# A change to a kernel

A Trainium2 kernel in raw Bass. Each change is traced through the code before it is run; then its result is given, and at the end why.

## The inputs

From the reference program:

~~~python
kernel_name = 'mk_flamingo_gated_d1_seqx_r2_ee2f4d'
~~~

The reference program's inputs, by name, type and shape:

~~~text
x: float32 [2, 2048, 512]
ctx_1024: float32 [2, 77, 512]
g_xattn: float32 [1]
g_ffn: float32 [1]
L0_xattn_Wq: float32 [512, 512]
L0_xattn_bq: float32 [512]
L0_xattn_Wk: float32 [512, 512]
L0_xattn_bk: float32 [512]
L0_xattn_Wv: float32 [512, 512]
L0_xattn_bv: float32 [512]
L0_xattn_Wo: float32 [512, 512]
L0_xattn_bo: float32 [512]
L0_ffn_w1: float32 [2048, 512]
L0_ffn_b1: float32 [2048]
L0_ffn_w2: float32 [512, 2048]
L0_ffn_b2: float32 [512]
~~~

## The kernel

This version passes the check below. Parts that the changes do not touch are left out, as marked.

~~~python
from contextlib import ExitStack
import concourse.bass as bass
from concourse import mybir
F32 = mybir.dt.float32
F32R = mybir.dt.float32r
BF16 = mybir.dt.bfloat16
INT8 = mybir.dt.int8
ALU = mybir.AluOpType
ACT = mybir.ActivationFunctionType
AX = mybir.AxisListType
P = 128
D = 512
KD = D // P
HEADS = 16
DK = D // HEADS
B = 2
S = 2048
NK = 77
F = 2048
MF = F // P
CH = 512
TT = CH // P
NT = B * S // P
NC = B * S // CH
# ... lines 25 to 27 left out
MQ = 4
# ... lines 29 to 32 left out
MAGIC = 1.5 * 2.0**23
# ... lines 34 to 37 left out
def idle_turns(nc, sh, bank, n):
    for _ in range(n):
        nc.tensor.transpose(sh.ps[:, bank, 0:P], sh.ident[:], sh.ident[:])
def program(nc, x, x_t, ctx_t, wq_t, wk_t, wv_t, wo_t, bq, bk, bv, bo, w1_t, b1, w2_t, b2, g_xattn, g_ffn,
            eye, group_ones, out):
    with ExitStack() as whole:
        def keep(name, shape, dt=F32):
            return whole.enter_context(nc.sbuf_tensor(name, shape, dt))
        def sem(name):
            return whole.enter_context(nc.semaphore(name))
        sh = Shared()
        sh.x1 = keep("x1", [P, NT, D])
        sh.w1_i8 = keep("w1_i8", [P, KD, F], INT8)
        sh.ident = keep("ident", [P, P])
        sh.b1 = keep("b1_sb", [P, MF])
        sh.gate = keep("gate", [P, 2])
        sh.mean2 = keep("mean2", [P, NT])
        sh.rstd2 = keep("rstd2", [P, NT])
        sh.amax2 = keep("amax2", [P, NT])
        sh.sw1 = keep("sw1", [P, 1])
        sh.sw2 = keep("sw2", [P, 1])
        sh.x1_out = sem("x1_out")
        sh.h_in = [[sem(f"h_in{s}_{q}") for q in range(MF // MQ)] for s in range(2)]
        sh.h_in_kept = [[sem(f"h_in_kept{s}_{q}") for q in range(MF // MQ)] for s in range(2)]
        sh.x1_in = [sem(f"x1_in{s}") for s in range(2)]
        sh.ps = whole.enter_context(nc.psum_tensor("ps", [P, 8, 512], F32))
        sh.x1_dram = nc.dram_tensor("x1_dram", [NC, P, TT, D], F32, kind="Internal").ap()
        sh.h_dram = nc.dram_tensor("h_dram", [NC - KEPT, P, MF, CH], F32, kind="Internal").ap()
        with ExitStack() as early:
            sh.w1_q = early.enter_context(nc.sbuf_tensor("w1_q", [P, KD, F], BF16))
        with ExitStack() as attn:
            def sb(name, shape, dt=F32):
                return attn.enter_context(nc.sbuf_tensor(name, shape, dt))
            sh.wq_hi = sb("wq_hi", [P, KD, D], F32R)
            sh.wq_lo = sb("wq_lo", [P, KD, D], F32R)
            sh.wo_hi = sb("wo_hi", [P, KD, D], F32R)
            sh.wo_lo = sb("wo_lo", [P, KD, D], F32R)
# ... lines 75 to 77 left out
            sh.v = sb("v", [P, B, D])
            sh.bq = sb("bq_sb", [P, KD])
            sh.bo_gate = sb("bo_gate", [P, D])
            sh.pick = sb("pick", [P, GROUPS], F32R)
            sh.ones_g = sb("ones_g", [P, GROUPS, DK])
            sh.prob = sb("prob", [P, SLOTS, 2 * CH])
            attention(nc, sem, sh, x, x_t, ctx_t, wq_t, wk_t, wv_t, wo_t, bq, bk, bv, bo, w1_t, b1, g_xattn,
                      g_ffn, eye, group_ones)
        with ExitStack() as mlp:
            sh.h_q0 = mlp.enter_context(nc.sbuf_tensor("h_q0", [P, MF, CH], BF16))
            sh.w2_q = mlp.enter_context(nc.sbuf_tensor("w2_q", [P, MF, D], BF16))
# ... lines 89 to 95 stand in the diff
              eye, group_ones):
    ps, x1, prob, v = sh.ps, sh.x1, sh.prob, sh.v
    k_hi, k_lo, wq_hi, wq_lo, wo_hi, wo_lo = sh.k_hi, sh.k_lo, sh.wq_hi, sh.wq_lo, sh.wo_hi, sh.wo_lo
    x_v = x.rearrange("(c t p) d -> c p t d", p=P, t=TT)
    xt_v = x_t.rearrange("(k p) (c n) -> k c p n", p=P, n=CH)
    LAST = NC - 1
    with ExitStack() as own:
        def sb(name, shape, dt=F32):
            return own.enter_context(nc.sbuf_tensor(name, shape, dt))
# ... lines 105 to 110 left out
        xr = sb("xr", [P, 2, D])
        row = sb("row", [P, CH])
        xt_hi = sb("xt_hi", [P, KD, CH], F32R)
        xt_lo = sb("xt_lo", [P, KD, CH], F32R)
        q_hi = sb("q_hi", [P, KD, CH], F32R)
        q_lo = sb("q_lo", [P, KD, CH], F32R)
        neg_max = sb("neg_max", [P, TT, P])
        neg_max_t = sb("neg_max_t", [P, CH], F32R)
        c_sb = sb("c_sb", [P, GROUPS, CH])
        c_hi = sb("c_hi", [P, GROUPS, CH], F32R)
        c_lo = sb("c_lo", [P, GROUPS, CH], F32R)
        rsum = sb("rsum", [P, CH])
        rsum_g = sb("rsum_g", [P, CH])
# ... lines 124 to 128 left out
        cen = sb("cen", [P, D])
# ... lines 130 to 135 left out
        W1_T = NT - KD * F // D
# ... lines 137 to 140 left out
        w1_raw = flat_x1[:, W1_T * D:].rearrange("p (k f) -> p k f", k=KD)
        ctx_sb = flat_c[:, 0:KD * B * NK].rearrange("p (k n) -> p k n", k=KD)
        k_t = flat_c[:, 2 * CH:2 * CH + GROUPS * B * NK].rearrange("p (m n) -> p m n", m=GROUPS)
# ... lines 144 to 233 left out
        def batch(c):
            return c // (NC // B)
# ... lines 236 to 260 left out
        with nc.Block() as block:
            @block.sync
            def _(sp):
# ... lines 264 to 273 left out
                def load_xt(n, k):
                    if n >= 2 and k < 2:
                        sp.wait_ge(xt_lo_on, KD * (n - 1 - (n == AHEAD + 1)) + k + 3)
                    elif k >= 2:
# ... lines 278 to 296 left out
                sp.dma_start(bv_sb[:], as_row(bv).to_broadcast([P, D])).then_inc(v_in, 16)
# ... lines 298 to 302 left out
                sp.dma_start(sh.bo_gate[:], as_row(bo).to_broadcast([P, D])).then_inc(wo_in, 16)
# ... lines 304 to 316 left out
                for i in range(1, NC):
                    n = i + 1
                    if AHEAD < n < NC:
# ... lines 320 to 323 left out
                    if W1_T // TT <= i + 2 < NC:
# ... lines 325 to 331 left out
            def _(pe):
                def row_turn(n):
# ... lines 334 to 336 left out
                    elif n == 1:
# ... lines 338 to 378 left out
                def project_q(c, m):
# ... lines 380 to 383 left out
                    elif c >= 2:
                        pe.wait_ge(x1_on, TT * (c - 2) + m + 1)
                    elif m == 0:
# ... lines 387 to 410 left out
                def transpose_max(c):
# ... lines 412 to 414 left out
                    elif c < LAST:
# ... lines 416 to 421 left out
                def scores_by_key(c, g):
# ... lines 423 to 427 left out
                    for k, q in ((k_hi, q_hi), (k_hi, q_lo), (k_lo, q_hi)):
                        for r in range(4):
                            rows = slice(DK * r, DK * (r + 1))
# ... lines 431 to 434 left out
                    for r in range(4):
                        rows = slice(DK * r, DK * (r + 1))
# ... lines 437 to 440 left out
                def values(c, g):
# ... lines 442 to 446 left out
                    for r in range(4):
                        h = 4 * g + r
                        mm = nc.tensor.matmul(ps[DK * r:DK * (r + 1), BC, :], v[:, batch(c), h * DK:(h + 1) * DK],
                                              prob[:, (h // 2) % SLOTS, (h % 2) * CH:(h % 2 + 1) * CH],
                                              start=True, stop=True)
                    mm.then_inc(av_mm, 1)
                def sums(c, g):
                    if g == 0:
                        pe.wait_ge(rsum_on, c)
                    for r in range(4):
                        h = 4 * g + r
                        mm = nc.tensor.matmul(ps[DK * r:DK * (r + 1), BS, :], sh.ones_g[:, g, :],
                                              prob[:, (h // 2) % SLOTS, (h % 2) * CH:(h % 2 + 1) * CH],
# ... lines 460 to 495 left out
                def project_k(m):
                    pe.wait_ge(k_in, 80)
                    bank, at = divmod(m, 3)
                    for k in range(KD):
                        mm = nc.tensor.matmul(ps[:, bank, at * B * NK:(at + 1) * B * NK], wk_raw[:, k, m * P:(m + 1) * P],
# ... lines 501 to 538 left out
                def step(i):
# ... lines 540 to 600 left out
                def last_steps():
# ... lines 602 to 610 left out
                    pe.wait_ge(c_on, GROUPS * NC)
# ... lines 612 to 625 left out
                idle_turns(nc, sh, BS, 10)
                first_step()
                pe.wait_ge(w_lo_on, KD)
                for i in range(1, NC):
                    step(i)
                last_steps()
            @block.scalar
            def _(act):
                def split_k(b):
                    if b:
                        act.wait_ge(s_mm, PAIRS * (NC // B))
                        act.wait_ge(k_split, b)
                        act.wait_ge(k_kept, 1)
                        src = sh.k_t1[:, :, :]
                    else:
                        act.wait_ge(k_biased, GROUPS)
                        act.wait_ge(k_zeroed, 1)
                        src = k_t[:, :, 0:NK]
                    for r in range(4):
                        hi = k_hi[DK * r:DK * (r + 1), :, :].rearrange("p (g r) n -> p g r n", r=4)[:, :, r, :]
                        nc.scalar.copy(hi, src[DK * r:DK * (r + 1)]).then_inc(k_split_hi, 1)
# ... lines 647 to 700 left out
                def c_high(c, g):
                    act.wait_ge(cn_on, GROUPS * c + g + 1)
                    if c == LAST:
                        act.wait_ge(q_mm, KD * NC)
                    elif c:
# ... lines 706 to 713 left out
                def round_w1(k):
                    act.wait_ge(w1max_on, KD + 3)
                    nc.scalar.activation(w1_raw[:, k, :], w1_raw[:, k, :], ACT.Copy, bias=MAGIC,
# ... lines 717 to 751 left out
                def step(i):
                    n = i + 1
                    older, nxt = i >= 2, n < NC
# ... lines 755 to 802 left out
                def last_steps():
                    c_copy(LAST, GROUPS - 1)
                    act.wait_ge(sum_mm, GROUPS * NC)
# ... lines 806 to 831 left out
                for i in range(1, NC):
                    step(i)
                last_steps()
            @block.vector
            def _(dve):
# ... lines 837 to 860 left out
                def q_scale(c, m):
# ... lines 862 to 864 left out
                    nc.vector.tensor_tensor(bank, bank, row[:], ALU.mult).then_inc(q_scaled, 1)
                def q_low(c, m):
                    dve.wait_ge(q_hi_on, KD * c + m + 1)
                    nc.vector.scalar_tensor_tensor(q_lo[:, m, :], ps[:, q_bank(c, m), :],
                                                   sh.bq[:, m:m + 1], q_hi[:, m, :].bitcast(F32), ALU.add,
                                                   ALU.subtract).then_inc(q_lo_on, 1)
                def add_bv(b):
                    dve.wait_ge(v_mm, b + 1)
                    nc.vector.tensor_tensor(v[0:NK, b, :], ps[0:NK, W0 + b, :], bv_sb[0:NK, :], ALU.add
# ... lines 874 to 881 left out
                def divide(c, g):
# ... lines 883 to 889 left out
                    nc.vector.tensor_tensor(c_sb[:, g, :], c_sb[:, g, :], rsum_g[:], ALU.mult).then_inc(cn_on, 1)
# ... lines 891 to 894 left out
                def half_reciprocals(c, s):
                    cols = slice(s * CH // 2, (s + 1) * CH // 2)
# ... lines 897 to 899 left out
                    nc.vector.reciprocal(rsum[:, cols], ps[:, BS, cols]).then_inc((rsum_first_on, rsum_on)[s], 1)
# ... lines 901 to 904 left out
                def last_divide(g):
                    dve.wait_ge(c_on, GROUPS * LAST + g + 1)
                    dve.wait_ge(last_row_mm, g + 1)
                    nc.vector.tensor_tensor(c_sb[:, g, :], c_sb[:, g, :], ps[:, g, :], ALU.mult).then_inc(cn_on, 1)
                def residual(c, t):
# ... lines 910 to 912 left out
                    nc.vector.scalar_tensor_tensor(x1[:, n_, :], ps[:, out_bank(c, t), :], sh.gate[:, 0:1], x1[:, n_, :],
                                                   ALU.mult, ALU.add).then_inc(x1_on, 1)
# ... lines 915 to 949 left out
                def w1_scale():
# ... lines 951 to 953 left out
                    nc.vector.tensor_scalar(sh.sw1[:], wmax[:, 1:2], MIN_RANGE, 1.0 / QP, ALU.max,
                                            ALU.mult).then_inc(sw1_on, 1)
                    dve.wait_ge(sw1_on, 1)
                    nc.vector.reciprocal(wmax[:, 2:3], sh.sw1[:]).then_inc(w1max_on, 1)
                def first_step():
# ... lines 959 to 973 left out
                    nc.vector.tensor_scalar(sh.bo_gate[:], sh.bo_gate[:], sh.gate[:, 0:1], None,
                                            ALU.mult).then_inc(bog_on, 1)
# ... lines 976 to 981 left out
                def step(i):
# ... lines 983 to 1005 left out
                    elif i == AHEAD - 1:
# ... lines 1007 to 1011 left out
                    elif i == AHEAD - 1:
# ... lines 1013 to 1022 left out
                    if i + 2 < NC:
# ... lines 1024 to 1057 left out
                for r in range(4):
                    q = slice(DK * r, DK * (r + 1))
# ... lines 1060 to 1074 left out
                for m in range(GROUPS):
                    bank, at = divmod(m, 3)
                    nc.vector.tensor_scalar(k_t[:, m, :], ps[:, bank, at * B * NK:(at + 1) * B * NK], bk_sb[:, m:m + 1], float(DK) ** -0.5,
                                            ALU.add, ALU.mult).then_inc(k_biased, 1)
                first_step()
                for i in range(1, NC):
                    step(i)
                last_steps()
            @block.gpsimd
            def _(pool):
                def rstd_1(c):
                    pool.wait_ge(ln1_aggr, TT * c + TT)
                    nc.gpsimd.tensor_scalar(ve1[:], mv1[:, :, 1], EPS, 1.0, ALU.add, ALU.mult).then_inc(ln1_ve, 1)
# ... lines 1088 to 1095 left out
                def rstd_2(c):
                    cols = slice(c * TT, (c + 1) * TT)
                    pool.wait_ge(ln2_aggr, TT * c + TT)
                    nc.gpsimd.tensor_tensor(ve2[:], mv2[:, :, 1], eps_t[:], ALU.add).then_inc(ln2_ve, 1)
                    nc.gpsimd.tensor_copy(sh.mean2[:, cols], mv2[:, :, 0]).then_inc(ln2_mean, 1)
                    pool.wait_ge(ln2_ve, c + 1)
                    nc.gpsimd.tensor_tensor(sh.rstd2[:, cols], ve2[:], minus_half[:], ALU.pow).then_inc(ln2_rstd, 1)
                def normalize2(c):
                    cols = slice(c * TT, (c + 1) * TT)
                    pool.wait_ge(ln2_rstd, c + 1)
                    pool.wait_ge(ln2_mean, c + 1)
                    nc.gpsimd.tensor_scalar(neg_mean[:], sh.mean2[:, cols], -1.0, 0.0, ALU.mult,
                                            ALU.add).then_inc(normal_on, 1)
# ... lines 1109 to 1111 left out
                    for t in range(TT):
                        xa = x1[:, TT * c + t, :]
                        nc.gpsimd.tensor_scalar(xa, xa, neg_mean[:, t:t + 1], sh.rstd2[:, TT * c + t:TT * c + t + 1],
                                                ALU.add, ALU.mult).then_inc(normal_on, 1)
# ... lines 1116 to 1120 left out
                def narrow_w1(k):
# ... lines 1122 to 1124 left out
                    nc.gpsimd.tensor_scalar(sh.w1_i8[:, k, :], w1_raw[:, k, :], -MAGIC, 1.0, ALU.add,
                                            ALU.mult).then_inc(w1_narrow, 1)
                def add_bias(c, t):
# ... lines 1128 to 1131 left out
                    nc.gpsimd.tensor_tensor(xa, xa, sh.bo_gate[:], ALU.add).then_inc(xg_on, 1)
                def split_k(b):
                    if b:
                        pool.wait_ge(w1_narrow, 3)
                        pool.wait_ge(s_mm, PAIRS * (NC // B))
                    src = sh.k_t1[:, :, :] if b else k_t[:, :, 0:NK]
                    for r in range(4):
                        pool.wait_ge(k_split_hi, 4 * b + r + 1)
                        q = slice(DK * r, DK * (r + 1))
                        hi = k_hi[q, :, :].bitcast(F32).rearrange("p (g r) n -> p g r n", r=4)[:, :, r, :]
                        last = nc.gpsimd.tensor_tensor(k_lo[q, :, :], src[q], hi, ALU.subtract)
                    last.then_inc(k_split, 1)
# ... lines 1144 to 1166 left out
                def step(i):
                    n = i + 1
                    nxt = n < NC
                    if batch(i) != batch(i - 1):
                        split_k(batch(i))
                    if i == 2:
                        narrow_w1(0)
                    if nxt and i >= 2:
                        for t in range(TT):
                            add_bias(n, t)
                    if i in (LAST - 2, LAST - 1):
                        normalize2(i - (LAST - 2))
                    if nxt:
                        for k in range(KD if n == AHEAD else 2):
                            xt_low(n, k)
                    else:
                        pool.wait_ge(q_mm, KD * NC)
                        for k in range(KD):
                            nc.gpsimd.tensor_copy(sh.w1_q[:, k, :], sh.w1_i8[:, k, :])
                    for g in range(GROUPS):
                        c_low(i - 1, g)
                    if i >= 2:
                        rstd_2(i - 2)
                    if nxt and n != AHEAD:
                        xt_low(n, 2)
                        xt_low(n, 3)
                    if i == 1:
                        for t in range(TT):
                            add_bias(n, t)
                    if n + 1 < NC:
                        rstd_1(n + 1)
                    if 2 <= i <= KD:
                        narrow_w1(i - 1)
# ... lines 1200 to 1204 left out
                nc.gpsimd.memset(mean_w[:], 1.0 / D).then_inc(mean_w_on, 1)
# ... lines 1206 to 1214 left out
                for i in range(1, NC):
                    step(i)
                last_steps()
def hidden(nc, sem, sh, w2_t, b2):
    ps, x1, hmax, x1_out = sh.ps, sh.x1, sh.hmax, sh.x1_out
    NJ = NC // 2
    PT = 2 * TT
# ... lines 1222 to 1226 left out
    h_kept = x1[:, :, :].rearrange("p t d -> p (t d)").rearrange("p (m n) -> p m n", m=MF)
    with ExitStack() as own:
        def sb(name, shape, dt=F32):
            return own.enter_context(nc.sbuf_tensor(name, shape, dt))
        xq_t = sh.h_sb[:, 1].rearrange("p q m n -> p (q m n)").bitcast(BF16).rearrange(
            "p (c k n) -> p c k n", c=NC, k=KD)
        w1_q = sh.w1_q
        w2_raw = sh.h_sb[:, 0].rearrange("p q m n -> p (q m) n")
        h_ring = sh.xo[:, :, :, :].rearrange("p s t d -> p (s t d)").rearrange("p (r n) -> p r n", r=RING)
        ident_b = sb("ident_b", [P, P], BF16)
        y = sb("y", [P, YS, D])
        xq = sb("xq", [P, YS, D], BF16)
        w2m = sb("w2m", [P, MF])
        xmax = sb("xmax", [P, NT])
        sc = sb("sc", [P, 8])
        rs2 = sb("rs2", [P, NT])
# ... lines 1243 to 1257 left out
        words_on = sem("words_on")
        h_mm = sem("h_mm")
        h_on = sem("h_on")
        hmax_on = sem("hmax_on")
        h_out = [sem(f"h_out{s}") for s in range(RING)]
        w2max_on = sem("w2max_on")
        w2max_mm = sem("w2max_mm")
        w2_rounded = sem("w2_rounded")
        w2_done = sem("w2_done")
# ... lines 1267 to 1274 stand in the diff
            return (scaled_dve, BY_DVE.index(u) + 1) if u in BY_DVE else (scaled_act, u + 1 - sum(v < u for v in BY_DVE))
        def rounded_value(u):
            return ROUNDED.index(u) + 1
        def first_bank(m):
            return (4, 6, 0)[m] if m < 3 else 2 * (m % 2)
        with nc.Block() as block:
            @block.sync
            def _(sp):
                w2_v = w2_t.rearrange("(m p) d -> p m d", p=P)
                def store_h(j, m):
                    sp.wait_ge(h_on, MF * j + m + 1)
                    if not isinstance(j, int):
                        apart(sp)
                    pair = slice(2 * j, 2 * j + 2) if isinstance(j, int) else bass.ds(2 * j, 2)
# ... lines 1289 to 1297 left out
                sp.dma_start(sh.b2[:], b2.rearrange("(o d) -> o d", o=1).to_broadcast([P, D])).then_inc(b2_in, 16)
                with sp.Fori(1, NJ - KEPT // 2) as j:
                    for m in range(MF):
                        store_h(j, m)
                sp.wait_ge(x1_out, 16 * NC)
                sp.wait_ge(b2_in, 16)
                for s in range(RING):
                    sp.wait_ge(h_out[s], 16 * (NJ - KEPT // 2) * (MF // RING))
                sp.wait_ge(hmax_on, MF * (NJ - 1))
                for s in range(2):
                    sp.dma_start(sh.xo[:, s, :, :], sh.x1_dram[NC - KEPT + s]).then_inc(sh.x1_in[s], 16)
                sp.wait_ge(h_mm, MF * (NJ - 1))
                for q in range(NJ - 1):
                    sp.dma_start(sh.h_sb[:, 1, q, :, :], sh.h_dram[1][:, q * MQ:(q + 1) * MQ, :]
                                 ).then_inc(sh.h_in[1][q], 16)
                for q in range(MF // MQ):
                    sp.wait_ge(w2_done, q + 1)
                    sp.dma_start(sh.h_sb[:, 0, q, :, :], sh.h_dram[0][:, q * MQ:(q + 1) * MQ, :]
                                 ).then_inc(sh.h_in[0][q], 16)
            @block.tensor
            def _(pe):
                def transposes(n, u):
                    pe.wait_ge(xq_on, n - PT + 1)
                    if isinstance(n, int) and n == PT:
                        pe.wait_ge(ident_b_on, 1)
                        pe.wait_ge(h_on, 1)
                    if not isinstance(n, int) or n >= PT + 2:
                        pe.wait_ge(xqt_on, n - PT - 1)
                    bank = ps[:, T0 if u % 2 == 0 else T1, 0:256].bitcast(BF16)
                    for k in range(KD):
# ... lines 1328 to 1349 stand in the diff
                                                  xq_t[:, one(2 * j + s), k, :], start=(k == 0),
                                                  stop=(k == KD - 1))
                            if by_half and k == KD - 1 and s == 0:
                                mm.then_inc(h_mm, 1)
                        mm.then_inc(h_mm, 1)
                        if last and m == 1:
                            pe.wait_ge(w2max_on, MF + 1)
                            nc.tensor.transpose(ps[:, TW, 0:P], sc[:, 5:6].to_broadcast([P, P]),
                                                sh.ident[:]).then_inc(w2max_mm, 1)
                        if m in T_AT and not last:
                            transposes(PT * (j + 1) + T_AT.index(m), T_AT.index(m))
                idle_turns(nc, sh, TX, 4)
                pe.wait_ge(xmax_on, 2)
                nc.tensor.transpose(ps[:, TX, 0:P], sc[:, 0:1].to_broadcast([P, P]), sh.ident[:]).then_inc(xmax_mm, 1)
                pe.wait_ge(xmax_on, 3)
                for k in range(KD):
                    mm = nc.tensor.transpose(turned(PT - 1)[:, k * P:(k + 1) * P], x1[:, PT - 1, k * P:(k + 1) * P],
# ... lines 1367 to 1377 stand in the diff
                with pe.Fori(1, NJ - 1) as j:
                    step(j, False, False)
                step(NJ - 1, False, True)
                idle_turns(nc, sh, 6, 16)
            @block.scalar
            def _(act):
                def transposed(j, u):
                    act.wait_ge(xqt_mm, PT * (j - 1) + u + 1)
                    dst = xq_t[:, one(2 * j + u // TT), :, (u % TT) * P:(u % TT + 1) * P]
                    if not isinstance(j, int):
                        dst = dst.rearrange("p o k n -> p (o k) n")
                    bank = ps[:, T0 if u % 2 == 0 else T1, 0:256].bitcast(BF16)
                    nc.scalar.copy(dst, bank.rearrange("p (k n) -> p k n", k=KD)).then_inc(xqt_on, 1)
# ... lines 1391 to 1397 stand in the diff
                            if m == 0:
                                act.wait_ge(y_on, NT - PT)
                        else:
                            dst = h_ring[:, m % RING, :]
# ... lines 1402 to 1411 stand in the diff
                        nc.scalar.activation(dst.rearrange("p (s n) -> p s n", s=2),
                                             ps[:, bank:bank + 2, :], ACT.Gelu,
                                             bias=b1s[:, m:m + 1], scale=sc[:, 4:5]).then_inc(h_on, 1)
                        if m in T_AT and not last:
                            transposed(j + 1, T_AT.index(m))
                act.wait_ge(xs_on, 2)
                for u in range(PT):
                    if u not in BY_DVE:
                        if u >= YS:
                            act.wait_ge(words_on, rounded_value(u - YS))
                        if u == PT - 1:
                            act.wait_ge(turned_last, 1)
                        nc.scalar.activation(y[:, u % YS, :], turned(u), ACT.Copy, bias=MAGIC,
                                             scale=sc[:, 3:4]).then_inc(scaled_act, 1)
                act.wait_ge(xs_on, 5)
                step(0, False)
                with act.Fori(1, NJ - 1) as j:
                    step(j, False)
                step(NJ - 1, True)
            @block.vector
            def _(dve):
                nc.vector.tensor_tensor(xmax[:], sh.amax2[:], sh.rstd2[:], ALU.mult).then_inc(xmax_on, 1)
# ... lines 1434 to 1438 left out
                nc.vector.tensor_scalar(sc[:, 2:3], sc[:, 1:2], MIN_RANGE, 1.0 / QP, ALU.max,
                                        ALU.mult).then_inc(xs_on, 1)
# ... lines 1441 to 1443 left out
                def scaled(u):
                    if u >= YS:
                        dve.wait_ge(words_on, rounded_value(u - YS))
                    nc.vector.tensor_scalar(y[:, u % YS, :], turned(u), sc[:, 3:4], MAGIC, ALU.mult,
                                            ALU.add).then_inc(scaled_dve, 1)
                def rounded(u):
                    dve.wait_ge(*scaled_value(u))
# ... lines 1451 to 1458 stand in the diff
                    rounded(u)
                nc.vector.tensor_scalar(rs2[:], sh.rstd2[:], sc[:, 3:4], None, ALU.mult).then_inc(xs_on, 1)
                nc.vector.tensor_tensor(sc[:, 4:5], sc[:, 2:3], sh.sw1[:], ALU.mult).then_inc(xs_on, 1)
                dve.wait_ge(xs_on, 4)
                nc.vector.tensor_scalar(b1s[:], sh.b1[:], sc[:, 4:5], None, ALU.mult).then_inc(xs_on, 1)
                rounded(7)
                def round_tile(n, u):
                    dve.wait_ge(y_on, n - PT + 1)
                    if not isinstance(n, int) or n >= PT + YS:
                        dve.wait_ge(xqt_mm, n - YS - PT + 1)
                    apart(dve)
                    nc.vector.tensor_scalar(xq[:, u % YS, :], y[:, u % YS, :], MAGIC, -MAGIC, ALU.add,
                                            ALU.add).then_inc(xq_on, 1)
                def step(j, last):
                    for m in range(MF):
# ... lines 1474 to 1484 stand in the diff
                            nc.vector.tensor_reduce(hmax[:, n + 1:n + 2], src[:, CH:2 * CH], AX.X, ALU.max,
                                                    apply_absolute_value=True).then_inc(hmax_on, 1)
                            continue
                        nc.vector.tensor_reduce(dst, src, AX.X, ALU.max, apply_absolute_value=True).then_inc(hmax_on, 1)
                        if last and m == 0:
                            dve.wait_ge(w2max_mm, 1)
                            nc.vector.tensor_reduce(sc[:, 6:7], ps[:, TW, 0:P], AX.X, ALU.max).then_inc(w2max_on, 1)
                            dve.wait_ge(w2max_on, MF + 2)
                            nc.vector.tensor_scalar(sh.sw2[:], sc[:, 6:7], MIN_RANGE, 1.0 / QP, ALU.max,
                                                    ALU.mult).then_inc(w2max_on, 1)
                            dve.wait_ge(w2max_on, MF + 3)
                            nc.vector.reciprocal(sc[:, 7:8], sh.sw2[:]).then_inc(w2max_on, 1)
                        if m in W2_AT and not last and not isinstance(j, int):
                            k = bass.ds((j - 1) * (MF // 2) + W2_AT.index(m), 1)
                            nc.vector.tensor_reduce(w2m[:, k], w2_raw[:, k, :], AX.X, ALU.max,
                                                    apply_absolute_value=True).then_inc(w2max_on, 1)
                step(0, False)
                dve.wait_ge(w2_in, 16)
                with dve.Fori(1, NJ - 1) as j:
                    step(j, False)
# ... lines 1505 to 1507 left out
                step(NJ - 1, True)
            @block.gpsimd
            def _(pool):
                def normalized(n):
                    if n < PT + YS:
                        pool.wait_ge(words_on, PT)
                    else:
                        pool.wait_ge(xq_on, n - YS - PT + 1)
                    nc.gpsimd.tensor_scalar(y[:, n % YS, :], x1[:, n, :], sh.mean2[:, n:n + 1], rs2[:, n:n + 1],
                                            ALU.subtract, ALU.mult).then_inc(y_on, 1)
                nc.gpsimd.tensor_copy(ident_b[:], sh.ident[:]).then_inc(ident_b_on, 1)
                pool.wait_ge(xs_on, 3)
                for n in range(PT, NT):
                    normalized(n)
                pool.wait_ge(w2max_on, MF + 4)
                for q in range(4):
                    w = w2_raw[:, 4 * q:4 * q + 4, :]
                    nc.gpsimd.tensor_scalar(w, w, sc[:, 7:8], MAGIC, ALU.mult, ALU.add).then_inc(w2_rounded, 1)
                    pool.wait_ge(w2_rounded, q + 1)
                    nc.gpsimd.tensor_scalar(sh.w2_q[:, 4 * q:4 * q + 4, :], w, -MAGIC, 1.0, ALU.add, ALU.mult
                                            ).then_inc(w2_done, 1)
def output(nc, sem, sh, out):
    ps, w2_q, h_sb, xo, x1_in = sh.ps, sh.w2_q, sh.h_sb, sh.xo, sh.x1_in
    out_v = out.rearrange("(c t p) d -> c p t d", p=P, t=TT)
    NJ = NC // 2
    NQ = MF // MQ
    h_kept = sh.x1[:, :, :].rearrange("p t d -> p (t d)").rearrange("p (m s n) -> p m s n", m=MF, s=2)
    with ExitStack() as own:
        def sb(name, shape, dt=F32):
            return own.enter_context(nc.sbuf_tensor(name, shape, dt))
        h_q = (sh.h_q0, sb("h_q1", [P, MF, CH], BF16))
        hs = sb("hs", [P, 6])
        b2s = sb("b2s", [P, D])
        hs_on = sem("hs_on")
        hmax_mm = sem("hmax_mm")
        h_rnd_first = sem("h_rnd_first")
        hq_first = sem("hq_first")
# ... lines 1545 to 1547 left out
        y_mm = sem("y_mm")
        out_on = sem("out_on")
        out_done = [sem(f"out_done{s}") for s in range(2)]
        def at(a, j, s):
            return a[s + (2 * (j - 1) if j else NC - KEPT)]
        def h_piece(j, s, q):
            return h_sb[:, s, q, :, :] if j % 2 else h_kept[:, q * MQ:(q + 1) * MQ, s, :]
        def h_in(j, s, q):
            return sh.h_in[s][q] if j % 2 else sh.h_in_kept[s][q]
        def h_in_value(j):
            return 16 * ((j + 1) // 2)
        with nc.Block() as block:
            @block.sync
            def _(sp):
# ... lines 1562 to 1568 stand in the diff
                                     ).then_inc(h_in(j, s, q), 16)
                def load_x1(j, s):
                    sp.wait_ge(out_done[s], 16 * j)
                    sp.dma_start(xo[:, s, :, :], at(sh.x1_dram, j, s)).then_inc(x1_in[s], 16)
                def store(j, s):
                    sp.wait_ge(out_on, TT * (2 * j + s) + TT)
                    sp.dma_start(at(out_v, j, s), xo[:, s, :, :]).then_inc(out_done[s], 16)
# ... lines 1576 to 1580 left out
                load_h(2, 1, range(2, NQ))
                load_h(3, 0)
                store(0, 1)
                load_x1(1, 1)
                load_h(3, 1)
                for j in range(1, NJ - 1):
                    for s in range(2):
# ... lines 1588 to 1607 stand in the diff
                            mm = nc.tensor.matmul(ps[:, 4 * s + t, :], h_q[s][:, m, t * P:(t + 1) * P], w2_q[:, m, :],
                                                  start=(m == 0), stop=(m == MF - 1))
                        mm.then_inc(y_mm, 1)
                idle_turns(nc, sh, 6, 4)
                pe.wait_ge(hs_on, 1)
# ... lines 1613 to 1633 stand in the diff
                        act.wait_ge(y_mm, TT * (u - 1))
                    for q in range(NQ):
                        act.wait_ge(h_rnd, NQ * (u - 1) + q + 1)
                        nc.scalar.activation(h_q[u % 2][:, q * MQ:(q + 1) * MQ, :], h_piece(u // 2, u % 2, q),
                                             ACT.Copy, bias=-MAGIC).then_inc(hq_on, 1)
            @block.vector
            def _(dve):
                nc.vector.tensor_reduce(hs[:, 0:1], sh.hmax[:], AX.X, ALU.max).then_inc(hs_on, 1)
                dve.wait_ge(hmax_mm, 1)
                nc.vector.tensor_reduce(hs[:, 1:2], ps[:, 7, 0:P], AX.X, ALU.max).then_inc(hs_on, 1)
                dve.wait_ge(hs_on, 2)
                nc.vector.tensor_scalar(hs[:, 2:3], hs[:, 1:2], MIN_RANGE, 1.0 / QP, ALU.max,
                                        ALU.mult).then_inc(hs_on, 1)
                dve.wait_ge(hs_on, 3)
                nc.vector.reciprocal(hs[:, 3:4], hs[:, 2:3]).then_inc(hs_on, 1)
                dve.wait_ge(hs_on, 4)
                def rounded(j, s):
                    for q in range(NQ):
                        src = h_piece(j, s, q)
                        if j:
                            dve.wait_ge(h_in(j, s, q), h_in_value(j))
                        nc.vector.tensor_scalar(src, src, hs[:, 3:4], MAGIC, ALU.mult, ALU.add).then_inc(h_rnd, 1)
                def results(j, s):
                    for t in range(TT):
# ... lines 1658 to 1668 stand in the diff
                nc.vector.tensor_scalar(b2s[:], sh.b2[:], hs[:, 4:5], None, ALU.mult).then_inc(hs_on, 1)
                rounded(0, 1)
                for u in range(NC):
                    if u < NC - 2:
                        rounded(u // 2 + 1, u % 2)
                    results(u // 2, u % 2)
            @block.gpsimd
            def _(pool):
                pool.wait_ge(hs_on, 6)
                with pool.Fori(0, NJ) as j:
                    for s in range(2):
                        pool.wait_ge(x1_in[s], 16 * j + 16)
                        for t in range(TT):
                            nc.gpsimd.tensor_tensor(xo[:, s, t, :], xo[:, s, t, :], b2s[:], ALU.add
# ... lines 1683 to 1685 left out
def kernel(x, ctx_1024, g_xattn, g_ffn, L0_xattn_Wq, L0_xattn_bq, L0_xattn_Wk, L0_xattn_bk, L0_xattn_Wv,
# ... lines 1687 to 1697 left out
    data = {
        "x": np.asarray(x).reshape(B * S, D), "x_t": t(np.asarray(x).reshape(B * S, D)), "ctx_t": t(np.asarray(ctx_1024).reshape(B * NK, D)),
# ... lines 1700 to 1708 left out
    out = nc.dram_tensor("out_0", (B * S, D), F32, kind="ExternalOutput").ap()
# ... lines 1710 to 1712 left out
    return r.results[0]["out_0"].reshape(B, S, D)
~~~

## The check

Each version is built for the chip and then run in the instruction-level simulator with its race detector on. The run must end, and the outputs must be finite and agree with the reference within bounds. A version can fail by a data race, a semaphore race, a deadlock, NaN or inf, wrong values, a read of memory that it has not written, or a refusal by the build. The simulator fills memory that was never written with NaN and refuses most reads of bytes that still belong to an earlier tile. The race detector takes semaphore waits and drains, with what follows from them, as order. Queue order serves between TensorE's matmuls and transposes, except in the row-tile case below; on another engine it does not order a compute instruction's write after an earlier compute instruction's read, whatever the distance. It also counts as data races, when nothing orders them, two engines on one PSUM bank and 32-partition quadrant, reads included; two matmuls from different row tiles of one tiling mode into one bank and quadrant; and two Pool instructions in which different Q7 cores both read or both write the same 16 partitions, the cores being counted from each operand's start partition. A wait on an engine's compute instruction covers its earlier compute instructions. Most reads of SBUF or PSUM bytes last written under another tensor's name are refused, padding included.

## Change 1, to the kernel above

~~~diff
--- before.py
+++ after.py
@@ -89,7 +89,7 @@
             sh.h_sb = mlp.enter_context(nc.sbuf_tensor("h_sb", [P, 2, MF // MQ, MQ, CH], F32))
             sh.xo = mlp.enter_context(nc.sbuf_tensor("xo", [P, 2, TT, D], F32))
             sh.b2 = mlp.enter_context(nc.sbuf_tensor("b2_sb", [P, D], F32))
-            sh.hmax = mlp.enter_context(nc.sbuf_tensor("hmax", [P, NC // 2 * MF + 1], F32))
+            sh.hmax = mlp.enter_context(nc.sbuf_tensor("hmax", [P, NC // 2 * MF + 2], F32))
             hidden(nc, sem, sh, w2_t, b2)
             output(nc, sem, sh, out)
 def attention(nc, sem, sh, x, x_t, ctx_t, wq_t, wk_t, wv_t, wo_t, bq, bk, bv, bo, w1_t, b1, g_xattn, g_ffn,
@@ -1267,8 +1267,8 @@
         T0, T1, TX, TW = 4, 5, 3, 7
         def one(j):
             return j if isinstance(j, int) else bass.ds(j, 1)
-        BY_DVE = (2, 5)
-        ROUNDED = (0, 2, 1, 3, 4, 5, 6, 7)
+        BY_DVE = (1, 5)
+        ROUNDED = (0, 1, 2, 3, 4, 5, 6, 7)
         def turned(u):
             return ps[:, (u + TT) % 8, :]
         def scaled_value(u):
@@ -1328,22 +1328,27 @@
                         mm = nc.tensor.transpose(bank[:, k * P:(k + 1) * P], xq[:, u % YS, k * P:(k + 1) * P],
                                                  ident_b[:])
                     mm.then_inc(xqt_mm, 1)
-                def half(m, s):
-                    pe.wait_ge(words_on, PT if s else TT)
-                    if m == 2 and s == 0:
-                        pe.wait_ge(*scaled_value(TT))
+                def first_pair(m, pr):
+                    pe.wait_ge(words_on, 2 * pr + 2)
+                    if pr == 0 and m:
+                        pe.wait_ge(*scaled_value(2 * m))
+                    cols = slice(pr * CH // 2, (pr + 1) * CH // 2)
                     for k in range(KD):
-                        mm = nc.tensor.matmul(ps[:, first_bank(m) + s, :], w1_q[:, k, m * P:(m + 1) * P],
-                                              xq_t[:, s, k, :], start=(k == 0), stop=(k == KD - 1))
-                    if s:
-                        mm.then_inc(h_mm, 1)
+                        nc.tensor.matmul(ps[:, first_bank(m), cols], w1_q[:, k, m * P:(m + 1) * P],
+                                         xq_t[:, 0, k, cols], start=(k == 0), stop=(k == KD - 1))
+                def second_half(m):
+                    pe.wait_ge(words_on, PT)
+                    for k in range(KD):
+                        mm = nc.tensor.matmul(ps[:, first_bank(m) + 1, :], w1_q[:, k, m * P:(m + 1) * P],
+                                              xq_t[:, 1, k, :], start=(k == 0), stop=(k == KD - 1))
+                    mm.then_inc(h_mm, 1)
                 def step(j, first, last):
                     if not first:
                         pe.wait_ge(xqt_on, PT * j)
                     for m in range(3 if first else 0, MF):
                         if not first or m > 3:
                             pe.wait_ge(h_on, MF * j + m - 1)
-                        by_half = last and m == MF - 1
+                        by_half = last and m >= MF - 2
                         for k, s in ([(k, s) for s in range(2) for k in range(KD)] if by_half else
                                      [(k, s) for k in range(KD) for s in range(2)]):
                             mm = nc.tensor.matmul(ps[:, 2 * (m % 2) + s, :], w1_q[:, k, m * P:(m + 1) * P],
@@ -1367,11 +1372,12 @@
                                              sh.ident[:])
                 mm.then_inc(turned_last, 1)
                 pe.wait_ge(*scaled_value(0))
-                idle_turns(nc, sh, T0, 8)
+                idle_turns(nc, sh, T0, 6)
+                for pr in range(2):
+                    for m in range(3):
+                        first_pair(m, pr)
                 for m in range(3):
-                    half(m, 0)
-                for m in range(3):
-                    half(m, 1)
+                    second_half(m)
                     if m in T_AT:
                         transposes(PT + T_AT.index(m), T_AT.index(m))
                 step(0, True, False)
@@ -1391,7 +1397,8 @@
                 def step(j, last):
                     is_first = isinstance(j, int) and j == 0
                     for m in range(MF):
-                        act.wait_ge(h_mm, MF * j + m + 1)
+                        late = 1 if last and m == MF - 1 else 0
+                        act.wait_ge(h_mm, MF * j + m + 1 + late)
                         bank = first_bank(m) if is_first else 2 * (m % 2)
                         if last:
                             dst = h_kept[:, m, :]
@@ -1402,10 +1409,10 @@
                             act.wait_ge(h_out[m % RING], 16 * ((MF // RING) * j + m // RING))
                             if not isinstance(j, int) or m >= RING:
                                 act.wait_ge(hmax_on, MF * j + m + 1 - RING)
-                        if last and m == MF - 1:
+                        if last and m >= MF - 2:
                             nc.scalar.activation(dst[:, 0:CH], ps[:, bank, :], ACT.Gelu,
                                                  bias=b1s[:, m:m + 1], scale=sc[:, 4:5]).then_inc(h_on, 1)
-                            act.wait_ge(h_mm, MF * j + m + 2)
+                            act.wait_ge(h_mm, MF * j + m + 2 + late)
                             nc.scalar.activation(dst[:, CH:2 * CH], ps[:, bank + 1, :], ACT.Gelu,
                                                  bias=b1s[:, m:m + 1], scale=sc[:, 4:5]).then_inc(h_on, 1)
                             continue
@@ -1451,8 +1458,8 @@
                     nc.vector.tensor_scalar(xq_t[:, u // TT, :, (u % TT) * P:(u % TT + 1) * P],
                                             y[:, u % YS, :].rearrange("p (k n) -> p k n", k=KD), -MAGIC, 1.0,
                                             ALU.add, ALU.mult).then_inc(words_on, 1)
-                scaled(2)
-                for u in (0, 2, 1, 3):
+                scaled(1)
+                for u in range(TT):
                     rounded(u)
                 scaled(5)
                 for u in (4, 5, 6):
@@ -1474,11 +1481,12 @@
                         if m in Q_AT and not last:
                             u = Q_AT.index(m)
                             round_tile(PT * (j + 1) + u, u)
-                        dve.wait_ge(h_on, MF * j + m + 1)
+                        late = 1 if last and m == MF - 1 else 0
+                        dve.wait_ge(h_on, MF * j + m + 1 + late)
                         src = h_kept[:, m, :] if last else h_ring[:, m % RING, :]
-                        n = MF * j + m
+                        n = MF * j + m + late
                         dst = hmax[:, n:n + 1] if isinstance(n, int) else hmax[:, bass.ds(n, 1)]
-                        if last and m == MF - 1:
+                        if last and m >= MF - 2:
                             nc.vector.tensor_reduce(dst, src[:, 0:CH], AX.X, ALU.max,
                                                     apply_absolute_value=True).then_inc(hmax_on, 1)
                             dve.wait_ge(h_on, n + 2)
@@ -1562,7 +1570,7 @@
                 def load_h(j, s, qs=range(NQ)):
                     for q in qs:
                         if j == 2 and s == 0:
-                            sp.wait_ge(hq_first, MQ * (q + 1))
+                            sp.wait_ge(hq_first, MQ * (q + 1) + 1)
                         elif j >= 2:
                             sp.wait_ge(hq_on, NQ * (2 * (j - 2) + s - 1) + q + 1)
                         sp.dma_start(h_piece(j, s, q), at(sh.h_dram, j, s)[:, q * MQ:(q + 1) * MQ, :]
@@ -1588,20 +1596,34 @@
                         store(j, s)
                         load_x1(j + 1, s)
                 store(NJ - 1, 0)
-                for t in range(TT):
+                for t in range(TT - 1):
                     sp.wait_ge(out_on, TT * (NC - 1) + t + 1)
                     sp.dma_start(at(out_v, NJ - 1, 1)[:, t, :], xo[:, 1, t, :]).then_inc(out_done[1], 16)
+                for c in range(2):
+                    cols = slice(c * D // 2, (c + 1) * D // 2)
+                    sp.wait_ge(out_on, TT * NC + c)
+                    sp.dma_start(at(out_v, NJ - 1, 1)[:, TT - 1, cols], xo[:, 1, TT - 1, cols]
+                                 ).then_inc(out_done[1], 16)
                 sp.wait_ge(out_done[0], 16 * NJ)
-                sp.wait_ge(out_done[1], 16 * (NJ - 1 + TT))
+                sp.wait_ge(out_done[1], 16 * (NJ + TT))
             @block.tensor
             def _(pe):
                 def step(j, s):
                     u = 2 * j + s
+                    first = isinstance(j, int) and j == 0
                     for t in range(TT):
-                        if not isinstance(j, int):
+                        if not first:
                             pe.wait_ge(out_on, TT * u + t - 7)
-                        if isinstance(j, int) and t == TT - 1:
+                        if first and t == TT - 1:
                             pe.wait_ge(hs_on, 2)
+                        if isinstance(u, int) and u == NC - 1 and t == TT - 1:
+                            for c in range(2):
+                                cols = slice(c * D // 2, (c + 1) * D // 2)
+                                for m in range(MF):
+                                    mm = nc.tensor.matmul(ps[:, 4 * s + t, cols], h_q[s][:, m, t * P:(t + 1) * P],
+                                                          w2_q[:, m, cols], start=(m == 0), stop=(m == MF - 1))
+                                mm.then_inc(y_mm, 1)
+                            continue
                         for m in range(MF):
                             if t == 0 and m % MQ == 0:
                                 pe.wait_ge(hq_on, NQ * (u - 1) + m // MQ + 1)
@@ -1613,21 +1635,29 @@
                 nc.tensor.transpose(ps[:, 7, 0:P], hs[:, 0:1].to_broadcast([P, P]), sh.ident[:]).then_inc(hmax_mm, 1)
                 idle_turns(nc, sh, 6, 14)
                 for m in range(MF):
-                    pe.wait_ge(hq_first, m + 1)
                     for t in range(TT):
+                        if t == 0:
+                            pe.wait_ge(hq_first, m + 2 if m else 1)
+                        elif m == 0 and t == TT // 2:
+                            pe.wait_ge(hq_first, 2)
                         mm = nc.tensor.matmul(ps[:, t, :], h_q[0][:, m, t * P:(t + 1) * P], w2_q[:, m, :],
                                               start=(m == 0), stop=(m == MF - 1))
                         if m == MF - 1:
                             mm.then_inc(y_mm, 1)
                 step(0, 1)
-                with pe.Fori(1, NJ) as j:
+                with pe.Fori(1, NJ - 1) as j:
                     step(j, 0)
                     step(j, 1)
+                step(NJ - 1, 0)
+                step(NJ - 1, 1)
             @block.scalar
             def _(act):
                 for m in range(MF):
-                    act.wait_ge(h_rnd_first, m + 1)
-                    nc.scalar.activation(h_q[0][:, m, :], h_kept[:, m, 0, :], ACT.Copy,
+                    cols = slice(0 if m else CH // 2, CH)
+                    act.wait_ge(h_rnd_first, m + 2)
+                    if m == 0:
+                        act.wait_ge(hq_first, 1)
+                    nc.scalar.activation(h_q[0][:, m, cols], h_kept[:, m, 0, cols], ACT.Copy,
                                          bias=-MAGIC).then_inc(hq_first, 1)
                 for u in range(1, NC):
                     if u >= 2:
@@ -1658,11 +1688,25 @@
                         n = TT * (2 * j + s) + t
                         dve.wait_ge(y_mm, n + 1)
                         dve.wait_ge(xb_on, n + 1)
+                        if n == NT - 1:
+                            for c in range(2):
+                                cols = slice(c * D // 2, (c + 1) * D // 2)
+                                dve.wait_ge(y_mm, n + 1 + c)
+                                nc.vector.scalar_tensor_tensor(xo[:, s, t, cols], ps[:, 4 * s + t, cols], hs[:, 4:5],
+                                                               xo[:, s, t, cols], ALU.mult, ALU.add).then_inc(out_on, 1)
+                            continue
                         nc.vector.scalar_tensor_tensor(xo[:, s, t, :], ps[:, 4 * s + t, :], hs[:, 4:5],
                                                        xo[:, s, t, :], ALU.mult, ALU.add).then_inc(out_on, 1)
-                for m in range(MF):
-                    src = h_kept[:, m, 0, :]
+                def scaled_first(m, cols):
+                    src = h_kept[:, m, 0, cols]
                     nc.vector.tensor_scalar(src, src, hs[:, 3:4], MAGIC, ALU.mult, ALU.add).then_inc(h_rnd_first, 1)
+                scaled_first(0, slice(0, CH // 2))
+                dve.wait_ge(h_rnd_first, 1)
+                nc.vector.tensor_scalar(h_q[0][:, 0, 0:CH // 2], h_kept[:, 0, 0, 0:CH // 2], -MAGIC, 1.0, ALU.add,
+                                        ALU.mult).then_inc(hq_first, 1)
+                scaled_first(0, slice(CH // 2, CH))
+                for m in range(1, MF):
+                    scaled_first(m, slice(0, CH))
                 nc.vector.scalar_tensor_tensor(hs[:, 4:5], hs[:, 2:3], sh.sw2[:, 0:1], sh.gate[:, 1:2], ALU.mult,
                                                ALU.mult).then_inc(hs_on, 1)
                 dve.wait_ge(hs_on, 5)
~~~

### Trace

1. The hunks in order.
- `hmax` grows from 65 to 66 columns.
- `BY_DVE` becomes (1, 5), `ROUNDED` the identity; `scaled_dve`, `scaled_act`, `words_on` values shift.
- `half` becomes `first_pair` (column halves of banks 4, 6, 0) and `second_half` (banks 5, 7, 1); `by_half` covers m = 14, 15 of the last step (`h_mm`).
- 6 idle turns on bank 4, new call order.
- ScalarE `late` on `h_mm`; split Gelu for m = 14, 15 (`h_on`).
- VectorE prologue: `scaled(1)`, `rounded(0..3)`.
- VectorE `late` on `h_on`, `hmax` index, split reduces.
- `load_h` waits `hq_first` one higher.
- Last output tile stored in two halves (`out_on`, `out_done[1]`); TensorE `step` splits bank 7 into two column groups (`y_mm`).
- `hq_first` waits on TensorE; last pair unrolled; ScalarE m = 0 takes half the columns.
- VectorE `results` splits n = 31; `scaled_first`; VectorE writes `h_q[0][:, 0, 0:256]`.

2. Constants: NC = 8, NT = 32, NJ = 4, PT = 8, MF = 16, TT = 4. `turned(u)` is bank (u+4)%8: u = 0..7 gives 4, 5, 6, 7, 0, 1, 2, 3. `scaled_value`: u0 act 1, u1 dve 1, u2 act 2, u3 act 3, u4 act 4, u5 dve 2, u6 act 5, u7 act 6. `rounded_value(u)` = u+1, and VectorE rounds 0, 1, 2, 3, 4, 5, 6, 7 in that order, so the table matches.

3. Can the prologue lock? ScalarE u waits `words_on >= u-YS+1`, which VectorE gives after `rounded(u-YS)`, itself needing only earlier scalings. `scaled(1)` and `scaled(5)` wait the same way on roundings issued before them. The line setting YS is left out; for YS of 2 or more each wait points backwards.

4. Does `first_pair` overwrite a bank still being read? (m=0, pr=0), bank 4: `pe.wait_ge(*scaled_value(0))` precedes the idle turns. (1, 0), bank 6 = `turned(2)`: waits `scaled_value(2)` = act 2. (2, 0), bank 0 = `turned(4)`: waits `scaled_value(4)` = act 4. Operand: pr = 0 reads `xq_t[:, 0, k, 0:256]`, written by `rounded(0)`, `rounded(1)`, wait `words_on >= 2`; pr = 1 reads 256:512, wait `words_on >= 4`. `second_half` writes banks 5, 7, 1 (u = 1, 3, 5) after `words_on >= 8`, and every `rounded(u)` waited for its scaling.

5. Two groups in one bank: the Trainium skill, "PSUM — Partial Sum Buffer", states that a first matmul clears the written-bits of the whole bank but leaves the data, and warns against two groups open at once. The pr = 0 group runs k = 0..3 to its end before pr = 1 starts, so its columns keep their finished sums. `h_mm` rises once per m, in `second_half`, the later TensorE instruction.

6. Last step, j = 3. `h_mm`: m = 13 gives 62; m = 14 gives 63, 64; m = 15 gives 65, 66. ScalarE m = 14 waits 63, then 64; m = 15 waits 48+15+1+1 = 65, then 66. `h_on` likewise ends 63, 64, 65, 66. TensorE m = 14 waits `h_on >= 61` (m = 12, banks 0, 1), m = 15 waits 62 (m = 13, banks 2, 3). The Gelu of bank 0 overlaps only writes to banks 1, 2, 3. VectorE m = 14: n = 62, waits 63, writes column 62, waits 64, writes 63; m = 15: n = 64, waits 65 and 66, columns 64, 65. All 66 columns are written before the reduce in `output`.

7. `hq_first` now has two incrementing engines. Can 1 be met by ScalarE? Its m = 0 step holds `act.wait_ge(hq_first, 1)` before its increment, so 1 is VectorE's and m+2 is ScalarE's step m. `h_rnd_first`: 1 = first half of m = 0, 2 = second half, m+2 = row m; ScalarE waits m+2. VectorE's read of the first half follows `dve.wait_ge(h_rnd_first, 1)`. TensorE m = 0: t = 0, 1 read columns 0:256 under wait 1; t = 2, 3 under wait 2; later m wait m+2. `load_h(2, 0)` piece q covers rows up to 4q+3, value 4q+5 = `MQ*(q+1)+1`. VectorE's read of row 0 lies behind `hq_first` 1 and so behind that wait. A bf16 SBUF output from fp32 on VectorE is the same form as in `rounded`.

8. Unrolled steps. `first` is true only for j = 0. `step(3, 0)`, u = 6, t = 0 waits `out_on >= 17`, result n = 16, bank 0; `step(3, 1)`, t = 3 waits 24, result n = 23, bank 7. These match the bank reuse eight tiles back.

9. The last tile, u = 7, s = 1, t = 3, bank 7. `y_mm` is 31 after n = 30. TensorE: c = 0 writes `ps[:, 7, 0:256]` in 16 matmuls, `y_mm` = 32; c = 1 writes `ps[:, 7, 256:512]` in 16 matmuls, `y_mm` = 33. No wait stands between the two groups; the only waits for this t are `out_on >= 24` before both. VectorE n = 31: c = 0 waits `y_mm >= 32` and reads `ps[:, 7, 0:256]`; c = 1 waits 33.

10. Is the c = 0 read ordered against the c = 1 matmuls? The read starts once `y_mm` is 32, the very point at which TensorE goes on with c = 1. TensorE has no wait on `out_on >= 32`, and VectorE's wait of 33 comes after the first read. Both touch bank 7 on all 128 partitions. The Trainium skill, "PSUM — Partial Sum Buffer", states that a TensorE write and a VectorE read in one bank and quadrant collide even at disjoint columns, and the check counts that pair as a data race. Nothing printed orders them, on any schedule: the suspicion leads to a bank conflict.

11. The rest. The values of the two groups are sound, c = 0 ending before c = 1 clears the bits. `out_on` reaches 32 after c = 0 and 33 after c = 1; the stores wait `TT*NC + c` = 32, 33. `out_done[1]` gets 3 whole stores, 3 tile stores and 2 half stores, 8 × 16 = 128 = `16*(NJ+TT)`. The half stores name disjoint columns of `out`.

12. Weighing. The `hidden` counts and bank waits close in steps 3 to 6, and the shared `hq_first` closes by ScalarE's wait for 1. One fault remains: VectorE's read of the first half of bank 7 against TensorE's writes to the second half, unordered on every schedule. The detector is expected to report it as a data race at the last tile.

Verdict before the run: it fails with a data race (chance of passing: 4 in 100).

### Result

The version failed with a data race.

~~~text
PsumBankConflict: PSUM bank conflict (core 0): DVE READ(ps) and the earlier PE WRITE(ps) both use PSUM bank 7, partitions 0-31, and nothing orders them: the earlier instruction is PE instruction #3014 and engine DVE is only synchronized with PE instructions through #2998.
Prior Instruction I-6810 :  PE Matmult out=[dt.float32@ps_set+3840:[[4096, 128], [1, 256]]] in=[dt.bfloat16@w2_q_set+7936:[[8192, 128], [1, 256]], dt.bfloat16@h_q1_set+8064:[[8192, 128], [1, 128]]] start_tensor_calc=False stop_tensor_calc=True tile_size=(128, 128) tile_position=(0, 0)  update:S[y_mm]++1
Current Instruction I-7088 : DVE TensorScalarPtr wait:S[y_mm]>=32 out=[dt.float32@xo_set+3584:[[4096, 128], [1, 256]]] in=[dt.float32@ps_set+3584:[[4096, 128], [1, 256]], dt.float32@hs_set+4:[[6, 128], [1, 1]], dt.float32@xo_set+3584:[[4096, 128], [1, 256]]] op0=AluOpType.mult reverse0=False op1=AluOpType.add reverse1=False apply_transpose=False is_tensor_scalar_addr=False is_scalar_tensor_tensor=True is_tensor_tensor_scan=False negate_second_output=False  update:S[out_on]++1
~~~

## Trying a fix

Step 10 found it: I-7088, the c = 0 read behind `y_mm` 32, and I-6810, the last c = 1 matmul, share bank 7. The repair must separate the halves by bank; bank 0 suits c = 1, since tile 24 frees it at `out_on` 25. Waiting instead would serialize the halves.

~~~diff
--- before.py
+++ after.py
@@ -1619,7 +1619,8 @@
                         if isinstance(u, int) and u == NC - 1 and t == TT - 1:
                             for c in range(2):
+                                pe.wait_ge(out_on, TT * u + t - 7 + c)
                                 cols = slice(c * D // 2, (c + 1) * D // 2)
                                 for m in range(MF):
-                                    mm = nc.tensor.matmul(ps[:, 4 * s + t, cols], h_q[s][:, m, t * P:(t + 1) * P],
+                                    mm = nc.tensor.matmul(ps[:, (4 * s + t + c) % 8, cols], h_q[s][:, m, t * P:(t + 1) * P],
                                                           w2_q[:, m, cols], start=(m == 0), stop=(m == MF - 1))
                                 mm.then_inc(y_mm, 1)
@@ -1693,5 +1694,5 @@
                                 cols = slice(c * D // 2, (c + 1) * D // 2)
                                 dve.wait_ge(y_mm, n + 1 + c)
-                                nc.vector.scalar_tensor_tensor(xo[:, s, t, cols], ps[:, 4 * s + t, cols], hs[:, 4:5],
+                                nc.vector.scalar_tensor_tensor(xo[:, s, t, cols], ps[:, (4 * s + t + c) % 8, cols], hs[:, 4:5],
                                                                xo[:, s, t, cols], ALU.mult, ALU.add).then_inc(out_on, 1)
                             continue
~~~

The c = 0 half stays in bank 7 and c = 1 moves to bank 0 on both engines, so the first read meets no write. TensorE waits `out_on` 25 before c = 1, which VectorE gives after tile 24 without needing tile 31, so no cycle arises. The counts of `y_mm`, `out_on` and `out_done` do not change. A second fault that the first hid, in the left-out lines or the shared `hq_first`, is the remaining risk and looks small. Chance of passing: 90 in 100.

The patched version passed the check.

The run confirms that the two halves in separate banks, with TensorE held at `out_on` 25, end the conflict; the patched version was not run on a chip. The patch cures the fault: the overlap of the first read with the second half's matmuls stays, and nothing of the change is given up. For c = 0 the added wait repeats the 24 already waited for. Moving c = 0 to bank 0 instead would also separate them.

## Why change 1 failed

The rule that decides the case comes from the Trainium skill, "PSUM — Partial Sum Buffer": two engines on one bank and quadrant collide even at disjoint columns. On a chip an overlap raises `PSUM_COLLISION` and readers mostly get wrong data (not run). In the passing kernel the last tile was read whole, after its last matmul, so no TensorE write to its bank could meet the read.

The trace in hindsight. Steps 9 and 10 decided it. Two sentences elsewhere are wrong without harm. In step 3, no rounding is issued before `scaled(1)`; for `YS` of 2 or more its `if u >= YS` is false and it does not wait. In step 6, the Gelu of bank 0 can also overlap the writes of `idle_turns(nc, sh, 6, 16)` to bank 6, another bank. Step 3 rested on the left-out value of `YS`. The patched version keeps the `hidden` prologue, the `late` counts and the two-engine `hq_first` unchanged, so the simulator raises no objection to what steps 3 to 8 and the store counts of step 11 cover; that pass settles nothing about the chip.

To carry over. When a matmul output is split into column halves so that the first half can be evacuated early, check which bank each half lands in: a VectorE or ScalarE read of one half while TensorE writes the other half of the same bank and quadrant is a collision. The two must be ordered or lie in different banks or quadrants. The writes of a half moved to another bank must be ordered after that bank's last use by another engine, by a new wait or by one that already stands.
